# A change to a kernel

A Trainium2 kernel in raw Bass. Each change is traced through the code before it is run; then its result is given, and at the end why.

## The inputs

The reference program's inputs, by name, type and shape:

~~~text
L0_attn_X: float32 [1, 1024, 256]
L0_attn_ln_w: float32 [256]
L0_attn_ln_b: float32 [256]
L0_attn_W_in: float32 [256, 768]
L0_attn_W_out: float32 [256, 256]
L0_ffn_Wg: float32 [8, 256, 256]
L0_ffn_Wu: float32 [8, 256, 256]
L0_ffn_Wd: float32 [8, 256, 256]
L0_ffn_Ga: float32 [2, 256, 64]
L0_ffn_Gb: float32 [2, 64, 256]
L0_ffn_Ua: float32 [2, 256, 64]
L0_ffn_Ub: float32 [2, 64, 256]
L0_ffn_Da: float32 [2, 256, 64]
L0_ffn_Db: float32 [2, 64, 256]
L0_ffn_Wr: float32 [256, 8]
L0_ffn_temperature: float32 [1]
L1_attn_Wq: float32 [256, 2048]
L1_attn_Wk: float32 [256, 2048]
L1_attn_Wv: float32 [256, 2048]
L1_attn_Wb: float32 [256, 16]
L1_attn_bb: float32 [16]
L1_attn_Wg: float32 [256, 2048]
L1_attn_Wo: float32 [2048, 256]
L1_attn_qconv_w: float32 [2048, 4]
L1_attn_qconv_b: float32 [2048]
L1_attn_kconv_w: float32 [2048, 4]
L1_attn_kconv_b: float32 [2048]
L1_attn_qn_w: float32 [128]
L1_attn_qn_b: float32 [128]
L1_attn_kn_w: float32 [128]
L1_attn_kn_b: float32 [128]
L1_ffn_gate_weight: float32 [16, 256]
L1_ffn_gate_up_weights: float32 [16, 352, 256]
L1_ffn_down_weights: float32 [16, 256, 176]
L1_ffn_shared_gate_up: float32 [704, 256]
L1_ffn_shared_down: float32 [256, 352]
~~~

## The kernel

This version passes the check below. Parts that the changes do not touch are left out, as marked.

~~~python
import math
from contextlib import ExitStack
import numpy as np
import concourse.bass as bass
import concourse.mybir as mybir
F32 = mybir.dt.float32
F32R = mybir.dt.float32r
BF16 = mybir.dt.bfloat16
ALU = mybir.AluOpType
ACT = mybir.ActivationFunctionType
AX = mybir.AxisListType.X
P = 128
T = 1024
NT = T // P
D = 256
DK = D // P
HALF = 512
# ... lines 18 to 27 left out
    def sb(self, name, shape, dt=F32):
        return self.ctx.enter_context(self.nc.sbuf_tensor(f"{self.tag}_{name}", shape, dt))
    def ps(self, name, shape, dt=F32):
        return self.ctx.enter_context(self.nc.psum_tensor(f"{self.tag}_{name}", shape, dt))
    def sem(self, name):
        handle = self.ctx.enter_context(self.nc.semaphore(f"{self.tag}_{name}"))
        Scope.used.append(handle.num)
        return handle
# ... lines 36 to 54 left out
    for half in range(2):
        cols = slice(half * HALF, (half + 1) * HALF)
# ... lines 57 to 65 left out
def copy_rows(act, rows, rows_ps, rows_scored, rows_copied):
    for half in range(2):
        cols = slice(half * HALF, (half + 1) * HALF)
        act.wait_ge(rows_scored, half + 1)
        act.activation(rows[:, cols], rows_ps[half], ACT.Copy).then_inc(rows_copied, 1)
class NormTail:
    JOBS = 4
    def __init__(self, s, ident, neg_half, x, acc, parts=None, xT=None, add=None, store=None, y=None, xn=None):
        self.ident, self.neg_half, self.x, self.acc = ident, neg_half, x, acc
        self.parts, self.xT, self.add, self.store = parts, xT, add, store
# ... lines 76 to 97 left out
    def act_x(self, act, j):
# ... lines 99 to 101 left out
        cols = slice(2 * j * P, (2 * j + 2) * P)
        if self.xT is not None:
            act.activation(self.xT[:, :, cols], self.turned[j][:, :, :], ACT.Copy)
        act.activation(self.parts[0][:, :, cols], self.turned[j][:, :, :], ACT.Copy).then_inc(self.high_done, 1)
# ... lines 106 to 121 left out
    def dve_jobs(self, dve, jobs, summed, count):
        both = {j: slice(2 * j, 2 * j + 2) for j in jobs}
# ... lines 124 to 126 left out
        for j in jobs:
            dve.wait_ge(summed, count(j))
# ... lines 129 to 166 left out
def down_norm_block(nc, tag, ident, neg_half, x, sources, w_down=None, w_parts=None, loaded=None, prefetch=None, **tail):
    with Scope(nc, tag) as s:
# ... lines 169 to 179 left out
        groups = [(0, 1), (2, 3)] if long else [(0, 1, 2, 3)]
# ... lines 181 to 186 left out
        with nc.Block() as block:
# ... lines 188 to 208 left out
            def _(act):
                if loaded is not None:
                    act.wait_ge(loaded, 16)
                for u, (h, n) in enumerate(units):
                    if split_w and h == 0 and n % 4 == 0:
                        c, r = chunks[n // 4], rows[n]
                        act.activation(w_parts[0][0:r, c, :], w_down[0:r, c, :], ACT.Copy).then_inc(w_high, 1)
# ... lines 216 to 252 left out
NH, DH = 16, 16
ROT = DH // 2
TERMS = 6
QROWS = TERMS * DH
# ... lines 257 to 259 left out
CW = DH + 1
GROUP = 4
NGROUP = NH // GROUP
SIDE = GROUP * DH
BLOCKS = ((0, 3), (1, 2), (2, 1))
BLOCK_ROWS = [slice(at, at + n * DH) for at, n in ((0, 3), (3 * DH, 2), (5 * DH, 1))]
def attention_block(nc, x, xn, context, ident, identb, neg_half, xT, tables, temps, sources, prefetch):
    x_tiles, ln_w, ln_b, w_in, rope_table = sources
    with Scope(nc, "attn") as s:
# ... lines 269 to 275 stand in the diff
        parts = [s.sb(f"part{b}", [P, 3, T], BF16) for b in range(2)]
        v = s.sb("v", [P, NT, NH, VW])
        stack = [s.sb(f"{m}_stack", [P, NH, T], BF16) for m in "qk"]
        q_stack, k_stack = stack
        row_max = s.sb("row_max", [P, NT, 2])
        whole_max = [s.sb(f"whole_max{b}", [P, NT]) for b in range(2)]
        max_rest = s.sb("max_rest", [P, NT])
# ... lines 283 to 296 stand in the diff
        ps_table = [[ps_q[0], ps_q[1]], [ps_q[2], ps_k[0]]]
        ps_first = [[ps_k[1], ps_k[2]], [ps_k[0], ps_q[2]]]
        ps_ln = ps_k[1][:, 0:2 * DK]
        ps_v = [ps_q[0], ps_q[1], ps_k[1], ps_k[2]]
        sem = s.sem
        const_zeroed, const_ready = sem("const_zeroed"), sem("const_ready")
        x_loaded = [sem(f"x_loaded{j}") for j in range(4)]
        rope_loaded, ln_loaded, first_loaded, rest_loaded, v_loaded = (
            sem(n) for n in ("rope_loaded", "ln_loaded", "first_loaded", "rest_loaded", "v_loaded"))
# ... lines 306 to 308 left out
        shift_ready, rope_ready, table_turned, table_ready = (
            sem(n) for n in ("shift_ready", "rope_ready", "table_turned", "table_ready"))
        w_swapped, projected, v_projected, v_ones, v_copied = (
# ... lines 312 to 334 stand in the diff
            for g in range(SLOTS_ALL * NT):
                kk = g - K_LAG
# ... lines 337 to 339 left out
        def stack_block(eng, h, m, block):
            part, n = BLOCKS[block]
            at = m * SIDE + h % GROUP * DH
            src = parts[h // GROUP % 2][at:at + DH, :, :]
            src = src[:, 0:n, :] if m else src[:, part:part + 1, :].to_broadcast((DH, n, T))
            eng.dma_start(stack[m][BLOCK_ROWS[block], h, :], src).then_inc(stacked[h % 8], 16)
        with nc.Block() as block:
            @block.sync
            def _(sp):
                def stack_head(h):
# ... lines 350 to 355 stand in the diff
                load_x(1)
                load_x(2)
                load_x(3)
                for m in range(2):
                    sp.dma_start(w_qk[:, :, 0, m * SIDE:(m + 1) * SIDE], w_in[:, :, m * D:m * D + SIDE]).then_inc(first_loaded, 16)
                sp.dma_start(w_v[:, :, :], w_in[:, :, 2 * D:3 * D]).then_inc(v_loaded, 16)
                for m in range(2):
                    for k in range(DK):
                        sp.dma_start(w_qk[:, k, 1:NGROUP, m * SIDE:(m + 1) * SIDE],
                                     w_in[:, k, m * D + SIDE:(m + 1) * D].rearrange("p (g d) -> p g d", d=SIDE))\
                            .then_inc(rest_loaded, 16)
# ... lines 367 to 374 stand in the diff
                    other = h + FIRST_STACKED
# ... lines 376 to 381 stand in the diff
            def _(pool):
                one = dict(scalar1=1.0, scalar2=0.0, op0=ALU.mult, op1=ALU.add)
# ... lines 384 to 388 left out
                def rope_tables():
                    rows = [q.rearrange("p c (h d) -> p c h d", d=DH) for q in rope_rows]
                    pool.memset(rope_rows[0].rearrange("p c (h d) -> p (c h) d", d=DH)[:, :, ROT:DH], 1.0)
                    pool.memset(rope_rows[1].rearrange("p c (h d) -> p (c h) d", d=DH)[:, :, ROT:DH], 0.0)
                    pool.memset(half_scale[:, :], 1.0)
                    pool.wait_ge(rope_loaded, 16)
                    cos, sin = (rope[:, :, n, :].rearrange("p c (o j) -> p c o j", o=1).to_broadcast((P, NT, P // DH, ROT // 2))
                                for n in range(2))
                    first, second = (slice(e, ROT - 1 + e, 2) for e in range(2))
                    pool.tensor_scalar(rows[0][:, :, :, first], cos, **one)
                    pool.tensor_scalar(rows[0][:, :, :, second], cos, **one)
                    pool.tensor_scalar(rows[1][:, :, :, first], sin, scalar1=-1.0, scalar2=0.0, op0=ALU.mult, op1=ALU.add)
                    pool.tensor_scalar(rows[1][:, :, :, second], sin, **one)
                    pool.drain()
                    pool.memset(half_scale[0:SIDE, :], DH ** -0.5).then_inc(rope_ready, 1)
# ... lines 404 to 426 stand in the diff
                            pool.wait_ge(stacked[h % 8], 16 * 2 * len(BLOCKS) * (h // 8 + 1))
                    pool.tensor_scalar(high, plain, **one)
                    pool.drain()
                    pool.tensor_tensor(plain, plain, high, ALU.subtract)
                    pool.drain()
                    pool.tensor_scalar(middle, plain, **one)
                    pool.drain()
                    pool.tensor_tensor(low, plain, middle, ALU.subtract).then_inc(prepared, 1)
                    pool.drain()
                def split_maxima(h):
                    whole = whole_max[h % 2][:, :]
# ... lines 438 to 440 left out
                    pool.tensor_scalar(max_tok[:, 0, :], whole, **one)
                    pool.drain()
                    pool.tensor_tensor(max_rest[:, :], whole, max_tok[:, 0, :], ALU.subtract)
                    pool.drain()
                    pool.tensor_scalar(max_tok[:, 1, :], max_rest[:, :], **one)
# ... lines 446 to 451 stand in the diff
                pool.wait_ge(const_zeroed, 1)
                pool.drain()
                for m in (ident, identb):
                    i = pool.affine_select(out=m[:, :], in_=m[:, :], compare_op=ALU.not_equal, fill=1.0,
                                           base=0, pattern=[[-1, P]], channel_multiplier=1)
                i.then_inc(const_ready, 1)
# ... lines 458 to 488 stand in the diff
                def turn_inner(j):
                    pe.wait_ge(inner_ready, j + 1)
                    if j >= 2:
                        pe.wait_ge(xT_ready, j - 1)
                    for c in range(2):
                        for k in range(DK):
# ... lines 495 to 503 stand in the diff
                    pe.wait_ge(xT_ready, 2 * half + 2)
                    if half == 0 and m == 0:
                        pe.wait_ge(first_loaded, 32)
                    if half == 0 and m == 1:
# ... lines 508 to 542 stand in the diff
                        pe.wait_ge(max_copied, slot)
                    pe.transpose(turn_max_ps[0:MROWS * NT, :], max_tok[:, :, :].rearrange("p m c -> p (m c)"), identb[:, :])\
                        .then_inc(max_turned, 1)
                def turn_ctx(h):
                    pe.wait_ge(ctx_copied, h + 1)
                    if h + 3 <= NH:
                        pe.wait_ge(max_copied, h + 3)
                    else:
                        pe.wait_ge(ctx_done, h)
                    for c in range(4):
                        i = pe.transpose(ps_turn[:, c * P:(c + 1) * P], ctx_T[h % 2][:, c * P:(c + 1) * P], ident[:, :])
                    i.then_inc(ctx_turned, 1)
                def score_rows_q(g, b):
# ... lines 556 to 563 stand in the diff
                    pe.matmul(ps_q[n % 3][:, :], q_stack[0:QROWS, h, r * P:(r + 1) * P],
                              k_stack[0:QROWS, h, b * HALF:(b + 1) * HALF], start=True, stop=True).then_inc(scored_q, 1)
# ... lines 566 to 575 left out
                def weigh(w):
# ... lines 577 to 580 left out
                    for odd in range(2):
                        for b in range(2):
                            j = 2 * b + odd
                            i = pe.matmul(ps_ctx[j * VW:(j + 1) * VW, :], v[:, 2 * p + odd, h, :],
# ... lines 585 to 603 stand in the diff
                    if u == U_CTX and 3 <= n:
                        turn_ctx(n - 3)
                    for b in range(2):
                        if g is not None:
                            score_rows_q(g, b)
                        if kk is not None:
# ... lines 610 to 617 stand in the diff
            @block.scalar
            def _(act):
                def copy_table(n, half):
                    act.wait_ge(table_turned, 2 * n + half + 1)
                    act.activation(tables[:, n, half * HALF:(half + 1) * HALF], ps_table[n][half][:, :], ACT.Copy,
                                   scale=half_scale[:, 0:1]).then_inc(table_ready, 1)
                def copy_ln():
                    act.wait_ge(ln_turned, 1)
                    act.activation(inner_wb[:, :, :].rearrange("p n k -> p (n k)"), ps_ln, ACT.Copy).then_inc(ln_copied, 1)
                def copy_xT(j):
                    act.wait_ge(x_turned, j + 1)
                    if j == 0:
                        act.wait_ge(ln_copied, 1)
                    for k in range(DK):
                        i = act.activation(xT[:, k, 2 * j * P:(2 * j + 2) * P], turned[j][:, k, :], ACT.Identity,
                                           scale=inner_wb[:, 0, k:k + 1], bias=inner_wb[:, 1, k:k + 1])
                    i.then_inc(xT_ready, 1)
                def high(half):
                    cols = slice(half * HALF, (half + 1) * HALF)
                    act.wait_ge(rotated, half + 1)
                    act.activation(parts[0][:, 0, cols], temps[half][:, 0, :], ACT.Copy).then_inc(high_done, 1)
                def middle(half):
                    cols = slice(half * HALF, (half + 1) * HALF)
                    act.wait_ge(middle_rest, half + 1)
                    act.activation(parts[0][:, 1, cols], temps[half][:, 1, :], ACT.Copy).then_inc(middle_done, 1)
                def copy_values(n):
                    act.wait_ge(v_projected, n + 1)
                    if n == 0:
                        act.wait_ge(v_ones, 1)
                    for c in range(2):
                        i = act.activation(v[:, 2 * n + c, :, 0:DH],
                                           ps_v[n][:, c * D:(c + 1) * D].rearrange("p (h d) -> p h d", h=NH), ACT.Copy)
                    i.then_inc(v_copied, 1)
                def norm_x(c):
                    if c == 0:
# ... lines 653 to 664 stand in the diff
                    act.activation(max_rows[:, :], turn_max_ps[0:MROWS * NT, :], ACT.Copy).then_inc(max_copied, 1)
                def copy_ctx(h):
                    act.wait_ge(summed, NT // 2 * (h + 1))
# ... lines 668 to 673 stand in the diff
                    for b in range(2):
                        n = 2 * kk + b
# ... lines 676 to 679 left out
                for n, rows in enumerate((ln_w, ln_b)):
                    act.dma_start(ln_rows[n * DK:(n + 1) * DK, :], rows).then_inc(ln_loaded, 16)
                copy_ln()
# ... lines 683 to 690 stand in the diff
                high(0)
                middle(0)
# ... lines 693 to 695 left out
                middle(1)
                act.wait_ge(middle_done, 2)
# ... lines 698 to 705 stand in the diff
                    if u == U_COPY and 2 <= n < NH + 2:
# ... lines 707 to 719 stand in the diff
                    dve.wait_ge(x_loaded[j], 16)
                    tiles = slice(2 * j, 2 * j + 2)
# ... lines 722 to 727 left out
                    dve.tensor_scalar(var[:, tiles, 0], mean_var[:, tiles, 1], EPS, None, ALU.add)
                    dve.tensor_scalar(var[:, tiles, 1], mean_var[:, tiles, 1], 1.0 + EPS, EPS * EPS, ALU.mult, ALU.add)\
                        .then_inc(var_ready, 1)
                def norm(j):
                    dve.wait_ge(rstd_ready, j + 1)
                    for c in (2 * j, 2 * j + 1):
                        i = dve.tensor_scalar(inner[:, c, :], x[:, c, :], mean_var[:, c, 0:1], rstd[:, c, 1:2], ALU.subtract,
                                              ALU.mult)
# ... lines 736 to 743 left out
                def rotate(half):
                    dve.drain()
                    dve.tensor_tensor(temps[half][:, 0, :], temps[half][:, 0, :], temps[half][:, 1, :], ALU.add)\
                        .then_inc(rotated, 1)
# ... lines 748 to 752 left out
                def low(half):
                    cols = slice(half * HALF, (half + 1) * HALF)
                    dve.wait_ge(middle_done, half + 1)
                    dve.tensor_tensor(parts[0][:, 2, cols], temps[half][:, 1, :], parts[0][:, 1, cols], ALU.subtract)\
                        .then_inc(low_done, 1)
                def row_maxima(g):
# ... lines 759 to 764 left out
                    if r == NT - 1:
                        if h >= 2:
                            dve.wait_ge(max_split, h - 1)
                        dve.drain()
                        dve.tensor_tensor(whole_max[h % 2][:, :], row_max[:, :, 0], row_max[:, :, 1], ALU.max)\
# ... lines 770 to 788 stand in the diff
                variance(0)
                variance(1)
# ... lines 791 to 796 left out
                dve.scalar_tensor_tensor(shift[:, :], mean_var[:, :, 0], -1.0, rstd[:, :, 0], ALU.mult, ALU.mult)\
# ... lines 798 to 812 left out
class Tail:
    JOBS = 4
    def __init__(self, s, tag, ident, neg_half, x, xn, x_parts, acc, turned, second_norm=True):
        self.ident, self.neg_half, self.x, self.xn, self.parts = ident, neg_half, x, xn, x_parts
# ... lines 817 to 837 left out
    def minus_mean(self, dve, j, m):
        both = slice(2 * j, 2 * j + 2)
        return dve.scalar_tensor_tensor(self.shift[m][:, both], self.mean_var[m][:, both, 0], -1.0, self.rstd[m][:, both],
                                        ALU.mult, ALU.mult)
    def dve_first(self, dve, j, summed, count):
        dve.wait_ge(summed, count)
        self.variance(dve, j, "first", lambda c: self.acc[j][:, c, :]).then_inc(self.first_var, 1)
    def dve_second(self, dve, j, x_free=None):
# ... lines 846 to 850 left out
            i = dve.scalar_tensor_tensor(self.x[:, t, :], self.acc[j][:, c, :], self.rstd["first"][:, t:t + 1],
                                         self.x[:, t, :], ALU.mult, ALU.add)
# ... lines 853 to 855 left out
        self.variance(dve, j, "second", lambda c: self.x[:, 2 * j + c, :]).then_inc(self.second_var, 1)
    def dve_shift(self, dve, j):
        dve.wait_ge(self.second_rstd, j + 1)
        self.minus_mean(dve, j, "second").then_inc(self.shifted, 1)
    def dve_low(self, dve, j):
        cols = slice(2 * j * P, (2 * j + 2) * P)
# ... lines 862 to 864 left out
    def power(self, pool, j, m):
        both = slice(2 * j, 2 * j + 2)
# ... lines 867 to 870 left out
    def pool_second(self, pool, j):
        pool.wait_ge(self.second_var, j + 1)
        self.power(pool, j, "second").then_inc(self.second_rstd, 1)
# ... lines 874 to 883 left out
    def act_high(self, act, j):
        cols = slice(2 * j * P, (2 * j + 2) * P)
        act.wait_ge(self.x_turned, j + 1)
        act.activation(self.parts[0][:, :, cols], self.turned[j], ACT.Copy).then_inc(self.high_done, 1)
    def pe_turn(self, pe, j, free, count):
        pe.wait_ge(self.xn_ready, j + 1)
        pe.wait_ge(free, count)
# ... lines 891 to 910 left out
def rank_mask(dve, scores, mask, greater, same, earlier, n, top):
    a = scores.shape[1]
    other = scores.rearrange("p a (o j) -> p a o j", o=1).to_broadcast((P, a, n, n))
# ... lines 914 to 928 left out
def golden_block(nc, ident, neg_half, x, xn, context, x_parts, w_outs, experts_raw, weights, lora, earlier, w_dram, prefetch):
# ... lines 930 to 932 left out
    with Scope(nc, "gold") as s:
# ... lines 934 to 964 left out
        sem = s.sem
        ctx_turned, ctx_high_done, ctx_low_done = sem("ctx_turned"), sem("ctx_high_done"), sem("ctx_low_done")
# ... lines 967 to 989 left out
        with nc.Block() as block:
            @block.sync
            def _(sp):
# ... lines 993 to 1010 left out
                sp.dma_start(temp[:, :], temperature.rearrange("(o n) -> o n", o=1).to_broadcast((P, 1))).then_inc(r_loaded, 16)
# ... lines 1012 to 1031 left out
            def _(pe):
                def turn_context(h):
                    for k in range(DK):
# ... lines 1035 to 1037 left out
                        i.then_inc(ctx_turned, 1)
# ... lines 1039 to 1163 left out
            def _(act):
                def split_high(load):
# ... lines 1166 to 1172 left out
                    act.activation(high[load % 2][:, :, :, :], raw_of(load)[:, :, :, :], ACT.Copy).then_inc(w_high, 1)
                def context_high(h):
                    for k in range(DK):
                        act.wait_ge(ctx_turned, 2 * h + k + 1)
                        act.activation(ctx_high[:, k, h * HALF:(h + 1) * HALF], bank[2 * h + k][:, :], ACT.Copy)\
                            .then_inc(ctx_high_done, 1)
                def copy_low_rank():
# ... lines 1180 to 1182 left out
                    act.activation(flat[:, HALF:768], bank[1][:, 0:768 - HALF], ACT.Copy).then_inc(a_copied, 1)
                def copy_product(n):
                    act.wait_ge(producted, n + 1)
                    act.activation(product[n][:, :, :], ps_product[n % 2], ACT.Copy).then_inc(evacuated, 1)
                def copy_rows(done, count, out):
                    for h in range(2):
                        act.wait_ge(done, count(h))
                        act.activation(w_rows[h], rows_ps[h], ACT.Copy).then_inc(out, 1)
# ... lines 1191 to 1195 left out
                def down_part(n):
# ... lines 1197 to 1200 left out
                    act.activation(w_down_high[:, c, :], w_down[:, c, :], ACT.Copy).then_inc(down_high, 1)
# ... lines 1202 to 1275 left out
            def _(dve):
# ... lines 1277 to 1286 left out
                def hidden(u):
# ... lines 1288 to 1292 left out
                    dve.tensor_tensor(mids[:, tiles[u], half * HALF:(half + 1) * HALF], gated[u % 2], ps_up[u % 2][:, :],
                                      ALU.mult).then_inc(up_free, 1)
# ... lines 1295 to 1312 left out
                def router():
                    flat = "p a b -> p (a b)"
                    dve.wait_ge(scored, 1)
                    dve.tensor_scalar(z[:, :, :], logits, inv_temp[:, 0:1], -80.0, ALU.mult, ALU.max).then_inc(z_ready, 1)
# ... lines 1317 to 1416 left out
            def _(pool):
                def add_product(n):
# ... lines 1419 to 1425 left out
                    pool.tensor_tensor(dst, dst, product[n][:, :, :], ALU.add).then_inc(added, 1)
                def weigh(u):
# ... lines 1428 to 1432 left out
                    pool.tensor_tensor(out, out, weight[v % 4][:, :], ALU.mult).then_inc(weighted, 1)
# ... lines 1434 to 1469 left out
class LinearAttention:
    def __init__(self, s, ident, neg_half, w, x_parts, decay_dram, norm_row, norm_col, gated_out, early):
        self.ident, self.neg_half, self.w, self.x_parts = ident, neg_half, w, x_parts
        self.decay_dram, self.norm_row, self.norm_col, self.gated_out = decay_dram, norm_row, norm_col, gated_out
        self.wq, self.wk, self.wv, self.taps, self.wb, self.bias = early
        sb, ps, sem = s.sb, s.ps, s.sem
# ... lines 1476 to 1478 left out
        self.conv = [sb(f"conv_{m}", [P, T]) for m in "qk"]
        self.stats = [sb(f"stats_{m}", [P, NT, 6]) for m in "qk"]
        self.mean_var = [sb(f"mean_var_{m}", [P, NT, 2]) for m in "qk"]
        self.var_eps = [sb(f"var_eps_{m}", [P, NT]) for m in "qk"]
        self.rstd = [sb(f"rstd_{m}", [P, NT]) for m in "qk"]
        self.k_shift = sb("k_shift", [P, NT])
        self.normed = [sb(f"normed_{m}", [P, NT, HD]) for m in "qk"]
# ... lines 1486 to 1523 left out
        self.v_copied, self.v_dec_done, self.g_acted = sem("v_copied"), sem("v_dec_done"), sem("g_acted")
# ... lines 1525 to 1583 left out
    def pe(self, pe):
        xp, pair, tiled = self.x_parts, self.pair, self.tiled
        def project(weights, out, done):
            for half in range(2):
                cols = slice(half * HALF, (half + 1) * HALF)
                for k in range(DK):
                    i = matmul3(pe, out[:, cols], [q[:, k, :] for q in weights], [q[:, k, cols] for q in xp],
                                k == 0, k == DK - 1)
            i.then_inc(done, 1)
# ... lines 1593 to 1649 left out
        def project_gate(h):
            pe.wait_ge(self.g_split, h + 1)
            if h + 1 < LH:
                pe.wait_ge(self.v_copied, h + 2)
# ... lines 1654 to 1656 left out
        def project_v(j):
# ... lines 1658 to 1661 left out
            elif j == 1:
                pe.wait_ge(self.v_copied, 1)
# ... lines 1664 to 1721 left out
    def act(self, act):
        def high(m, src, done):
            act.activation(self.parts[m][0][:, :, :], src[:, :, :], ACT.Copy).then_inc(done, 1)
# ... lines 1725 to 1797 left out
        def copy_v(j):
# ... lines 1799 to 1803 left out
            act.activation(self.v_rows[p % 2][:, 4 * half:4 * half + 4, :, :].rearrange("p c m d -> p (c m d)"),
                           self.pair[0][:, :], ACT.Copy).then_inc(self.v_copied, 1)
# ... lines 1806 to 1841 left out
    def dve(self, dve):
# ... lines 1843 to 1864 left out
        def shift_k(h):
# ... lines 1866 to 1868 left out
            dve.scalar_tensor_tensor(self.k_shift[:, :], self.mean_var[1][:, :, 0], -1.0, self.rstd[1][:, :], ALU.mult,
                                     ALU.mult).then_inc(self.shift_ready, 1)
# ... lines 1871 to 1903 left out
        def variances(h, m, pair, rowed, rstd, var):
# ... lines 1905 to 1913 left out
            dve.tensor_scalar(self.var_eps[m][:, :], self.mean_var[m][:, :, 1], EPS, None, ALU.add).then_inc(var, 1)
# ... lines 1915 to 1942 left out
    def pool(self, pool):
        def low(m, src, high, done, count):
            pool.wait_ge(high, count)
# ... lines 1946 to 1957 left out
        def decay_q(h):
# ... lines 1959 to 1961 left out
            pool.tensor_tensor(q, q, self.q_T[:, :], ALU.mult).then_inc(self.q_dec_done, 1)
        def rows_k(h):
# ... lines 1964 to 1969 left out
            pool.tensor_tensor(self.k_rows[:, :, :], self.k_rows[:, :, :], rows[1], ALU.add).then_inc(self.k_rows_done, 1)
        def decay_v(h):
            pool.wait_ge(self.mix_exped, h + 1)
            pool.wait_ge(self.v_copied, h // 2 * 2 + 2)
# ... lines 1974 to 2033 left out
SLOTS = 3
RSLOTS = 3
class TopRouter:
    def __init__(self, s, ident, gate_weight, earlier, x_parts, w_dram, scratch):
        self.ident, self.gate_weight, self.earlier, self.x_parts, self.w_dram = ident, gate_weight, earlier, x_parts, w_dram
# ... lines 2039 to 2053 left out
    def sp_start(self, sp):
        sp.dma_start(self.gw[:, :], self.gate_weight).then_inc(self.loaded, 16)
        sp.dma_start(self.order[:, :, :], self.earlier.rearrange("(o a) b -> o a b", o=1).to_broadcast((P, NX, NX)))\
            .then_inc(self.loaded, 16)
# ... lines 2058 to 2061 left out
    def pe_start(self, pe):
        pe.wait_ge(self.loaded, 32)
# ... lines 2064 to 2083 left out
    def dve(self, dve):
        w, total = self.w[:, :, :], self.total[:, :]
        dve.wait_ge(self.loaded, 32)
# ... lines 2087 to 2102 left out
        dve.tensor_tensor(w, w, self.mask[:, :, :], ALU.mult).then_inc(self.w_ready, 1)
def glu_block(nc, tag, ident, x_parts, mids, down_T, base, groups, tiles, loads, routing, router=None):
    N = len(tiles)
    B = 1 if router else 2
    with Scope(nc, tag) as s:
# ... lines 2108 to 2120 left out
        loaded = [s.sem(f"loaded{b}") for b in range(SLOTS)]
# ... lines 2122 to 2145 left out
        with nc.Block() as block:
            @block.sync
            def _(sp):
                def weights(g, n, first):
# ... lines 2150 to 2153 left out
                    for what, rows, src in loads(g, n):
                        dst = {"gate": natural[n % SLOTS][rows, 0, :], "up": natural[n % SLOTS][rows, 1, :],
                               "down": down[n % SLOTS][:, :, rows]}[what]
                        sp.dma_start(dst, src).then_inc(loaded[n % SLOTS], 16)
                def group(g, first):
# ... lines 2159 to 2173 left out
            def _(pe):
                def turn(g, n, first):
                    at = g * N + n
                    rows = tiles[n]
                    pe.wait_ge(loaded[n % SLOTS], w_group[n % SLOTS] * g + w_upto[n])
# ... lines 2179 to 2190 left out
                def group(g, first):
# ... lines 2192 to 2209 left out
                if router:
                    pe.wait_ge(gate_taken, 2 * N * groups)
                    router.pe_end(pe)
            @block.scalar
            def _(act):
# ... lines 2215 to 2232 left out
                def group(g, first):
# ... lines 2234 to 2252 left out
            def _(dve):
# ... lines 2254 to 2265 left out
                def group(g, first):
# ... lines 2267 to 2280 left out
            def _(pool):
# ... lines 2282 to 2304 left out
                def group(g, first):
# ... lines 2306 to 2344 left out
def network(nc, a, rope_table, earlier_table, out):
# ... lines 2346 to 2355 left out
    with Scope(nc, "net") as net:
        ident = net.sb("ident", [P, P])
# ... lines 2358 to 2360 left out
        with Scope(nc, "early") as early:
# ... lines 2362 to 2364 left out
            lin_wq, lin_wk = ([early.sb(f"lin_w_{m}{b}", [P, DK, HD]) for b in range(2)] for m in "qk")
# ... lines 2366 to 2387 left out
            with Scope(nc, "s0") as s:
# ... lines 2389 to 2392 left out
                context = s.sb("context", [P, NT, D])
# ... lines 2394 to 2401 left out
                attention_block(
                    nc, x, xn, context, ident, identb, neg_half, xT=x_parts_raw[0], tables=x_parts_raw[1],
                    temps=[r[0][:, :, :, :].rearrange("p m k f -> p m (k f)") for r in ring],
# ... lines 2405 to 2413 left out
            with Scope(nc, "s2") as s:
# ... lines 2415 to 2422 left out
                down_norm_block(nc, "out2", ident, neg_half, x, [gated[:, k, :] for k in range(LH)], w_down=w_o,
                                loaded=w_o_loaded, parts=x_parts)
# ... lines 2425 to 2466 left out
~~~

## The check

Each version is built for the chip and then run in the instruction-level simulator with its race detector on. The run must end, and the outputs must be finite and agree with the reference within bounds. A version can fail by a data race, a semaphore race, a deadlock, NaN or inf, wrong values, a read of memory that it has not written, or a refusal by the build. The simulator fills memory that was never written with NaN and refuses most reads of bytes that still belong to an earlier tile.

## Change 1, to the kernel above

~~~diff
--- before.py
+++ after.py
@@ -269,7 +269,7 @@
         ln_rows, inner_wb = s.sb("ln_rows", [2 * DK, P]), s.sb("inner_wb", [P, 2, DK])
         rope = s.sb("rope", [P, NT, 2, ROT // 2])
         half_scale = s.sb("half_scale", [P, 1])
-        w_qk, w_swap = (s.sb(f"w_{n}", [P, DK, NGROUP, 2 * SIDE]) for n in ("qk", "swap"))
+        w_qk, w_swap = s.sb("w_qk", [P, DK, NGROUP, 2 * SIDE]), s.sb("w_swap", [P, DK, 2 * SIDE])
         w_v = s.sb("w_v", [P, DK, D])
         stats, mean_var = s.sb("stats", [P, NT, 6]), s.sb("mean_var", [P, NT, 2])
         var, rstd, shift = s.sb("var", [P, NT, 2]), s.sb("rstd", [P, NT, 2]), s.sb("shift", [P, NT])
@@ -283,14 +283,13 @@
         max_tok, max_rows = s.sb("max_tok", [P, MROWS, NT], BF16), s.sb("max_rows", [MROWS * NT, P], BF16)
         probs = s.sb("probs", [P, PB, T])
         ctx_T = [s.sb(f"ctx_T{b}", [P, HALF]) for b in range(2)]
-        whole = s.sb("whole", [P, 4, 2, CW])
-        inv = s.sb("inv", [P, 4, 2])
+        whole, inv = s.sb("whole", [P, 2, 4, 2, CW]), s.sb("inv", [P, 2, 4, 2])
         ps_q = [s.ps(f"rows_q{b}", [P, HALF]) for b in range(3)]
         ps_k = [s.ps(f"rows_k{b}", [P, HALF]) for b in range(3)]
         ps_ctx = s.ps("ctx", [P, HALF])
         ps_turn = s.ps("turn", [P, HALF])
         turn_max_ps = ps_turn[:, 0:64].bitcast(BF16)
-        piece_ps = ps_turn[:, 256:512]
+        piece_ps = ps_turn[:, 0:HALF // 2]
         inner = probs[:, 0:2, :].rearrange("p a (c d) -> p (a c) d", d=D)
         rope_rows = [probs[:, 2 + n, :].rearrange("p (c d) -> p c d", c=NT) for n in range(2)]
         turned = [b[:, :].rearrange("p (k t) -> p k t", k=DK) for b in (ps_ctx, ps_turn, ps_ctx, ps_turn)]
@@ -312,23 +311,25 @@
             sem(n) for n in ("w_swapped", "projected", "v_projected", "v_ones", "v_copied"))
         rotated, high_done, middle_rest, middle_done, low_done = (
             sem(n) for n in ("rotated", "high_done", "middle_rest", "middle_done", "low_done"))
-        pieced, piece_copied, prepared = sem("pieced"), sem("piece_copied"), sem("prepared")
+        pieced, piece_copied, prepared = (sem(n) for n in ("pieced", "piece_copied", "prepared"))
+        swapped = [sem(f"swapped{half}") for half in range(2)]
         stacked = [sem(f"stacked{b}") for b in range(8)]
         scored_q, maxed, whole_ready = sem("scored_q"), sem("maxed"), sem("whole_ready")
         max_split, max_turned, max_copied, max_stacked = (
             sem(n) for n in ("max_split", "max_turned", "max_copied", "max_stacked"))
         scored_k, exped = sem("scored_k"), sem("exped")
         summed, ctx_copied = sem("summed"), sem("ctx_copied")
-        ctx_turned, ctx_done = sem("ctx_turned"), sem("ctx_done")
+        ctx_turned, ctx_halved, ctx_done, inverted, normed = (
+            sem(n) for n in ("ctx_turned", "ctx_halved", "ctx_done", "inverted", "normed"))
         UNITS = NT * NH
         K_LAG, W_LAG = 13, 2
         U_MAX, U_CTX, U_COPY = 2, 3, 7
         SLOTS_ALL = NH + 2
-        PIECES = ((0, 0), (0, 4), (2, 4), (3, 4), (7, 4), (8, 4))
-        PREPARED_AFTER = {0: 1, 2: 2, 3: 3, 7: 4, 8: 5}
-        PIECE_AT = {first + r: (n, r) for n, first in enumerate(a * NT + u for a, u in PIECES) for r in range(4)}
+        PIECES = ((0, 0), (0, 2), (2, 5), (3, 5), (7, 5), (8, 5))
+        PREPARED_AFTER = {0: 0, 1: 1, 2: 2, 3: 3, 7: 4, 8: 5}
+        SWAPPED_AFTER = {1: 2, 2: 3, 6: 4, 7: 5}
+        PIECE_AT = {first + r: (n, r) for n, first in enumerate(a * NT + u for a, u in PIECES) for r in range(2)}
         PIECED_SLOT = {a: n for n, (a, u) in enumerate(PIECES)}
-        VALUES_AT = {1: 2, 2: 3}
         FIRST_STACKED = 3
         PREFETCH_AFTER = 14
         def units():
@@ -350,6 +351,10 @@
                     for n in range(len(BLOCKS)):
                         for m in range(2):
                             stack_block(sp, h, m, n)
+                def swap(n):
+                    sp.wait_ge(piece_copied, 2 * (n + 1))
+                    for e in range(2):
+                        sp.dma_start(temps[n % 2][e:P:2, 1, :], temps[n % 2][1 - e:P:2, 0, :]).then_inc(swapped[n % 2], 16)
                 def load_x(j):
                     sp.dma_start(x[:, 2 * j:2 * j + 2, :], x_tiles[:, 2 * j:2 * j + 2, :]).then_inc(x_loaded[j], 16)
                 load_x(0)
@@ -367,8 +372,11 @@
                 for n, done in enumerate((high_done, middle_done, low_done)):
                     sp.wait_ge(done, 2)
                     stack_block(sp, 0, 0, n)
-                for h in range(1, GROUP):
-                    stack_head(h)
+                stack_head(1)
+                swap(0)
+                swap(1)
+                stack_head(2)
+                stack_head(3)
                 for h in range(NH):
                     sp.wait_ge(max_copied, h + 1)
                     sp.dma_start(q_stack[QROWS:QROWS + MROWS, h, :], max_rows[:, :]).then_inc(max_stacked, 16)
@@ -376,6 +384,8 @@
                     if GROUP <= other < NH:
                         sp.wait_ge(prepared, 2 * (other // GROUP))
                         stack_head(other)
+                    if h in SWAPPED_AFTER:
+                        swap(SWAPPED_AFTER[h])
                     if h == PREFETCH_AFTER:
                         prefetch(sp)
             @block.gpsimd
@@ -404,23 +414,25 @@
                 def minus_ones(n):
                     value = float(np.uint32(0xBF80BF80).view(np.float32))
                     pool.memset(k_stack[QROWS:P, 4 * n:4 * n + 4, :].rearrange("p a b -> p (a b)").bitcast(F32), value)
-                def swap_weights(loaded, count, k, groups):
-                    pool.wait_ge(loaded, count)
-                    w, swapped = (q[:, k, groups, :].rearrange("p g (h d) -> p (g h) d", d=DH) for q in (w_qk, w_swap))
-                    first, second = (slice(e, ROT - 1 + e, 2) for e in range(2))
-                    pool.tensor_scalar(swapped[:, :, first], w[:, :, second], **one)
-                    pool.tensor_scalar(swapped[:, :, second], w[:, :, first], **one)
-                    pool.tensor_scalar(swapped[:, :, ROT:DH], w[:, :, ROT:DH], **one).then_inc(w_swapped, 1)
+                def swap_weights():
+                    pool.wait_ge(first_loaded, 32)
+                    for k in range(DK):
+                        w, out = (q.rearrange("p (h d) -> p h d", d=DH) for q in (w_qk[:, k, 0, :], w_swap[:, k, :]))
+                        first, second = (slice(e, ROT - 1 + e, 2) for e in range(2))
+                        pool.tensor_scalar(out[:, :, first], w[:, :, second], **one)
+                        pool.tensor_scalar(out[:, :, second], w[:, :, first], **one)
+                        pool.tensor_scalar(out[:, :, ROT:DH], w[:, :, ROT:DH], **one).then_inc(w_swapped, 1)
                 def prepare(n):
                     group, half = 1 + n // 2, n % 2
                     cols = slice(half * HALF, (half + 1) * HALF)
-                    plain, swapped = temps[half][:, 0, :], temps[half][:, 1, :]
+                    plain, other = temps[half][:, 0, :], temps[half][:, 1, :]
                     high, middle, low = (parts[group % 2][:, q, cols] for q in range(3))
-                    pool.wait_ge(piece_copied, 4 * (n + 1))
+                    pool.wait_ge(piece_copied, 2 * (n + 1))
+                    pool.wait_ge(swapped[half], 32 * (n // 2 + 1))
                     pool.tensor_tensor(plain, plain, tables[:, 0, cols], ALU.mult)
-                    pool.tensor_tensor(swapped, swapped, tables[:, 1, cols], ALU.mult)
+                    pool.tensor_tensor(other, other, tables[:, 1, cols], ALU.mult)
                     pool.drain()
-                    pool.tensor_tensor(plain, plain, swapped, ALU.add)
+                    pool.tensor_tensor(plain, plain, other, ALU.add)
                     pool.drain()
                     if group >= 2 and half == 0:
                         for h in range(GROUP * (group - 2), GROUP * (group - 1)):
@@ -446,6 +458,11 @@
                     pool.drain()
                     pool.tensor_tensor(max_tok[:, 2, :], max_rest[:, :], max_tok[:, 1, :], ALU.subtract)\
                         .then_inc(max_split, 1)
+                def weigh_ctx(h):
+                    pool.wait_ge(inverted, h + 1)
+                    out = context[:, :, h * DH:(h + 1) * DH].rearrange("p (b c) d -> p c b d", b=2)
+                    weights = inv[:, h % 2, :, :].rearrange("p c (b o) -> p c b o", o=1).to_broadcast((P, 4, 2, DH))
+                    pool.tensor_tensor(out, whole[:, h % 2, :, :, 0:DH], weights, ALU.mult).then_inc(normed, 1)
                 pool.memset(ident[:, :], 0.0)
                 pool.memset(identb[:, :], 0.0)
                 pool.memset(neg_half[:, :], -0.5).then_inc(const_zeroed, 1)
@@ -458,31 +475,30 @@
                 rope_tables()
                 power(0)
                 power(1)
-                for k in range(DK):
-                    swap_weights(first_loaded, 32, k, slice(0, 1))
+                swap_weights()
                 power(2)
                 power(3)
-                for k in range(DK):
-                    swap_weights(rest_loaded, 64, k, slice(1, NGROUP))
                 pool.drain()
                 for n in range(4):
                     minus_ones(n)
                 pool.drain()
-                prepare(0)
                 for h in range(NH):
                     split_maxima(h)
+                    if h >= 2:
+                        weigh_ctx(h - 2)
                     if h in PREPARED_AFTER:
                         prepare(PREPARED_AFTER[h])
+                weigh_ctx(NH - 2)
+                weigh_ctx(NH - 1)
             @block.tensor
             def _(pe):
-                def turn_table(n):
-                    if n == 0:
+                def turn_table(n, half):
+                    if n == 0 and half == 0:
                         pe.wait_ge(const_ready, 1)
                         pe.wait_ge(rope_ready, 1)
-                    for c in range(NT):
-                        i = pe.transpose(ps_table[n][c // 4][:, c % 4 * P:(c % 4 + 1) * P], rope_rows[n][:, c, :], ident[:, :])
-                        if c % 4 == 3:
-                            i.then_inc(table_turned, 1)
+                    for c in range(4):
+                        i = pe.transpose(ps_table[n][half][:, c * P:(c + 1) * P], rope_rows[n][:, 4 * half + c, :], ident[:, :])
+                    i.then_inc(table_turned, 1)
                 def turn_ln():
                     pe.wait_ge(ln_loaded, 32)
                     pe.transpose(ps_ln, ln_rows[:, :], ident[0:2 * DK, 0:2 * DK]).then_inc(ln_turned, 1)
@@ -495,9 +511,9 @@
                             i = pe.transpose(turned[j][:, k, c * P:(c + 1) * P], inner[:, 2 * j + c, k * P:(k + 1) * P],
                                              ident[:, :])
                     i.then_inc(x_turned, 1)
-                def project(out, w, group, cols):
+                def project(out, w, cols):
                     for k in range(DK):
-                        i = pe.matmul(out, w[:, k, group, :], xT[:, k, cols], start=(k == 0),
+                        i = pe.matmul(out, w[:, k, :], xT[:, k, cols], start=(k == 0),
                                       stop=(k == DK - 1))
                     return i
                 def project_first(half, m):
@@ -508,35 +524,35 @@
                         pe.wait_ge(w_swapped, DK)
                     if half == 1 and m == 0:
                         pe.wait_ge(table_ready, 4)
-                    project(ps_first[half][m][:, :], (w_qk, w_swap)[m], 0, slice(half * HALF, (half + 1) * HALF))\
+                    project(ps_first[half][m][:, :], (w_qk[:, :, 0, :], w_swap)[m], slice(half * HALF, (half + 1) * HALF))\
                         .then_inc(projected, 1)
                 def project_values(n):
                     pe.wait_ge(v_loaded, 16)
+                    if n >= 2:
+                        pe.wait_ge(rotated, 1)
                     for c in range(2):
                         for k in range(DK):
                             i = pe.matmul(ps_v[n][:, c * D:(c + 1) * D], xT[:, k, (2 * n + c) * P:(2 * n + c + 1) * P],
                                           w_v[:, k, :], start=(k == 0), stop=(k == DK - 1))
                     i.then_inc(v_projected, 1)
                 def project_piece(n, r):
-                    first = n % 2 * HALF + r * P
+                    first = n % 2 * HALF + r * HALF // 2
                     slot = PIECES[n][0]
-                    if r >= 1 or n == 1:
-                        pe.wait_ge(piece_copied, 4 * n + r)
+                    if r == 1 or n == 1:
+                        pe.wait_ge(piece_copied, 2 * n + r)
                     elif n == 0:
                         pe.wait_ge(xT_ready, 4)
-                        pe.wait_ge(w_swapped, 2 * DK)
                         pe.wait_ge(rest_loaded, 64)
                     elif slot >= 3:
                         pe.wait_ge(ctx_done, slot - 2)
                     else:
                         pe.wait_ge(max_copied, slot)
-                    project(piece_ps[:, 0:P], w_qk, 1 + n // 2, slice(first, first + P))
-                    project(piece_ps[:, P:2 * P], w_swap, 1 + n // 2, slice(first, first + P)).then_inc(pieced, 1)
+                    project(piece_ps, w_qk[:, :, 1 + n // 2, :], slice(first, first + HALF // 2)).then_inc(pieced, 1)
                 def turn_max(h):
                     slot = h
                     pe.wait_ge(max_split, h + 1)
                     if slot in PIECED_SLOT:
-                        pe.wait_ge(piece_copied, 4 * PIECED_SLOT[slot] + 4)
+                        pe.wait_ge(piece_copied, 2 * PIECED_SLOT[slot] + 2)
                     elif slot >= 3:
                         pe.wait_ge(ctx_done, slot - 2)
                     else:
@@ -556,8 +572,8 @@
                     h, r = divmod(g, NT)
                     if r == 0 and b == 0:
                         pe.wait_ge(stacked[h % 8], 16 * 2 * len(BLOCKS) * (h // 8 + 1))
-                    if g == 0 and b == 0:
-                        pe.wait_ge(v_copied, 2)
+                    if g == 0:
+                        pe.wait_ge(v_copied, b + 1)
                     n = 2 * g + b
                     if n >= 3:
                         pe.wait_ge(maxed, n - 2)
@@ -585,19 +601,21 @@
                                           probs[:, (2 * w + odd) % PB, b * HALF:(b + 1) * HALF],
                                           start=(p == 0), stop=(p == NT // 2 - 1))
                     i.then_inc(summed, 1)
-                turn_table(0)
+                turn_table(0, 0)
+                turn_table(0, 1)
                 turn_ln()
                 turn_inner(0)
-                turn_table(1)
+                turn_table(1, 0)
                 turn_inner(1)
+                turn_table(1, 1)
                 project_first(0, 0)
                 turn_inner(2)
                 turn_inner(3)
                 project_first(0, 1)
                 project_first(1, 0)
                 project_first(1, 1)
-                project_values(0)
-                project_values(1)
+                for n in range(4):
+                    project_values(n)
                 for n, u, g, kk, w in units():
                     if u == U_MAX and 1 <= n <= NH:
                         turn_max(n - 1)
@@ -610,8 +628,6 @@
                             score_rows_k(kk, b)
                     if n * NT + u in PIECE_AT:
                         project_piece(*PIECE_AT[n * NT + u])
-                    if g in VALUES_AT:
-                        project_values(VALUES_AT[g])
                     if w is not None:
                         weigh(w)
                 turn_ctx(NH - 1)
@@ -653,12 +669,12 @@
                         act.wait_ge(shift_ready, 1)
                     act.activation(xn[:, c, :], x[:, c, :], ACT.Identity, scale=rstd[:, c, 0:1], bias=shift[:, c:c + 1])
                 def copy_piece(n, r):
-                    act.wait_ge(pieced, 4 * n + r + 1)
+                    act.wait_ge(pieced, 2 * n + r + 1)
                     if n < 2:
                         act.wait_ge(low_done, n + 1)
                     else:
                         act.wait_ge(prepared, n - 1)
-                    act.activation(temps[n % 2][:, :, r * P:(r + 1) * P], piece_ps.rearrange("p (m t) -> p m t", m=2), ACT.Copy)\
+                    act.activation(temps[n % 2][:, 0, r * HALF // 2:(r + 1) * HALF // 2], piece_ps, ACT.Copy)\
                         .then_inc(piece_copied, 1)
                 def copy_max(h):
                     act.wait_ge(max_turned, h + 1)
@@ -668,6 +684,12 @@
                     if h >= 2:
                         act.wait_ge(ctx_turned, h - 1)
                     act.activation(ctx_T[h % 2][:, :], ps_ctx[:, :], ACT.Copy).then_inc(ctx_copied, 1)
+                def half_ctx(h):
+                    act.wait_ge(ctx_turned, h + 1)
+                    if h >= 2:
+                        act.wait_ge(normed, h - 1)
+                    view = ps_turn[:, :].rearrange("p (c b o w) -> p c b o w", c=4, b=2, o=2)
+                    act.activation(whole[:, h % 2, :, :, :], view[:, :, :, 0, 0:CW], ACT.Copy).then_inc(ctx_halved, 1)
                 def exp(kk):
                     if kk >= PB:
                         act.wait_ge(summed, (kk - PB) // 2 + 1)
@@ -683,8 +705,8 @@
                 copy_table(0, 0)
                 copy_xT(0)
                 copy_table(0, 1)
+                copy_xT(1)
                 copy_table(1, 0)
-                copy_xT(1)
                 copy_table(1, 1)
                 copy_xT(2)
                 copy_xT(3)
@@ -698,8 +720,8 @@
                 stack_block(act, 0, 1, 1)
                 act.wait_ge(low_done, 2)
                 stack_block(act, 0, 1, 0)
-                copy_values(0)
-                copy_values(1)
+                for n in range(4):
+                    copy_values(n)
                 for n, u, g, kk, w in units():
                     if u == U_MAX and 1 <= n <= NH:
                         copy_max(n - 1)
@@ -707,13 +729,13 @@
                         copy_ctx(n - 2)
                     if kk is not None:
                         exp(kk)
+                    if u == U_CTX and 3 <= n:
+                        half_ctx(n - 3)
                     if n * NT + u in PIECE_AT:
                         copy_piece(*PIECE_AT[n * NT + u])
-                    if g in VALUES_AT:
-                        copy_values(VALUES_AT[g])
-                    if n == 1 and u < 4:
-                        norm_x(2 * u)
-                        norm_x(2 * u + 1)
+                    if n == 0:
+                        norm_x(u)
+                half_ctx(NH - 1)
             @block.vector
             def _(dve):
                 def variance(j):
@@ -770,19 +792,12 @@
                             .then_inc(whole_ready, 1)
                         dve.drain()
                 def norm_ctx(h):
-                    dve.wait_ge(ctx_turned, h + 1)
+                    view = ps_turn[:, :].rearrange("p (c b o w) -> p c b o w", c=4, b=2, o=2)
+                    both = whole[:, h % 2, :, :, :]
+                    dve.wait_ge(ctx_halved, h + 1)
+                    dve.tensor_tensor(both, both, view[:, :, :, 1, 0:CW], ALU.add).then_inc(ctx_done, 1)
                     dve.drain()
-                    view = ps_turn[:, :].rearrange("p (c b o w) -> p c b o w", c=4, b=2, o=2)
-                    dve.tensor_copy(whole[:, :, :, :], view[:, :, :, 0, 0:CW])
-                    dve.drain()
-                    dve.tensor_tensor(whole[:, :, :, :], whole[:, :, :, :], view[:, :, :, 1, 0:CW], ALU.add)\
-                        .then_inc(ctx_done, 1)
-                    dve.drain()
-                    dve.reciprocal(inv[:, :, :], whole[:, :, :, DH])
-                    dve.drain()
-                    out = context[:, :, h * DH:(h + 1) * DH].rearrange("p (b c) d -> p c b d", b=2)
-                    weights = inv[:, :, :].rearrange("p c (b o) -> p c b o", o=1).to_broadcast((P, 4, 2, DH))
-                    dve.tensor_tensor(out, whole[:, :, :, 0:DH], weights, ALU.mult)
+                    dve.reciprocal(inv[:, h % 2, :, :], both[:, :, :, DH]).then_inc(inverted, 1)
                 dve.memset(v[:, :, :, DH:VW].rearrange("p a b c -> p (a b) c"), 0.0)
                 dve.drain()
                 dve.memset(v[:, :, :, DH:DH + 1].rearrange("p a b c -> p (a b) c"), 1.0).then_inc(v_ones, 1)
~~~

### Trace

1. Hunks in order.
- `w_swap` shrinks to `[P, DK, 128]`. `whole` and `inv` gain a leading pair. `piece_ps` moves to columns 0:256 of `ps_turn`.
- New semaphores are `swapped[0..1]`, `ctx_halved`, `inverted` and `normed`. Pieces become 6 x 2 of 256 columns, and `PREPARED_AFTER` and `SWAPPED_AFTER` are set.
- SP gets `swap(n)`, two DMAs between partitions of `temps`.
- Pool: `swap_weights` covers group 0 only, `prepare` waits on `swapped`, and `weigh_ctx` is new.
- PE: table turns are split, all four `project_values` come early, and pieces use one projection.
- ACT: copies are reordered, `half_ctx` is new, and `norm_x` moves to slot 0.
- DVE: `norm_ctx` keeps only the add and the reciprocal.

2. Space: `w_swap` drops from 4096 to 1024 bytes per partition. `whole` grows by 544 bytes and `inv` by 32. The sum falls.

3. Swap arithmetic. The old weights exchanged columns 0/1, 2/3, 4/5 and 6/7 of each head and copied 8..15 unchanged. The new DMA writes `temps[..][e:P:2, 1, :]` from `[1 - e:P:2, 0, :]`, so partitions 2i and 2i+1 trade places over all 128. Partition m*64 + 16h + d has the parity of d, so rows 0..7 match. Rows 8..15 now get a neighbour instead of themselves, but the sine rows there are `memset(... ROT:DH], 0.0)`, so the product is 0. The sign (-sin on even rows) still fits. The partition step of 2 sits in dim 0 of a DMA. The Trainium skill's one-row rule for dim 0 (SBUF page) names the compute engines, and its DMA rule forbids partition steps only in later dims.

4. Are temps ordered around the swap? For n=0, ACT `copy_piece(0, r)` waits `low_done` 1, so DVE has finished reading `temps[0][:, 1]`. Row 0 is written in 0:256 and 256:512. SP waits `piece_copied` 2 and posts 32 on `swapped[0]`. `prepare(0)` waits `swapped[0]` 32 before writing `plain` in place. For n=2, ACT waits `prepared` 1, which follows that wait, and SP waits `piece_copied` 6. The next pair of DMAs starts only after the 32 was consumed, and the wait is then 64. For n=5, SP waits 12 and Pool waits `swapped[1]` 96. Only full counts are waited for, as the DMA page of the Trainium skill asks. Both conflicts and mixed counts are closed.

5. Can SP's new waits stall the pipeline? Pieces fall at units 0,1; 2,3; 21,22; 29,30; 61,62; 69,70. `swap(0)` and `swap(1)` need `piece_copied` 2 and 4, from slot 0, which reads only head 0's stack. Heads 2 and 3 follow in time for slots 2 and 3. At h=1 SP sends the maxima for head 1, waits `prepared` 2, stacks head 4, then `swap(2)` waits 6 (slot 2, u=6). Head 2's maxima are copied in slot 3 u=2 and wanted in slot 3 u=5, so SP is free by then. `swap(4)` at h=6 waits 10 (slot 7 u=6), and head 7's rows are wanted in slot 8 u=5. `swap(5)` at h=7 waits 12 (slot 8 u=6), before head 8's maxima in slot 9. No cycle forms.

6. Pool chain. `prepare(0)` comes after `split_maxima(0)` (end of slot 0). `copy_piece(2)` in slot 2 needs `prepared` 1, which Pool can give in slot 1. At h=2 Pool waits `inverted` 1, from slot 3 u=3, then runs `prepare(2)`. `copy_piece(3)` in slot 3 u=5 needs `prepared` 2, given at h=1. `prepare(4)` at h=7 waits for the stacks of heads 4..7, the last issued by SP at h=4. `stack_head(12)` at h=9 waits `prepared` 6, given after h=8. All are reachable.

7. `ps_turn` now holds pieces in the same columns as `turn_max_ps`. Slot 0: `xT_ready` 4 frees the bank, then each piece waits for the previous copy (1, 2, 3). `turn_max(0)` waits `piece_copied` 4. Piece 2 waits `max_copied` 2, the copy from slot 2 u=2. Piece 3 follows `turn_ctx(0)` and waits `ctx_done` 1. That increment is on the DVE add, which waited for ACT's `ctx_halved`, so both readers are finished. `turn_max(3)` waits `piece_copied` 8. For slot 7, `ctx_done` 5 covers `turn_ctx(4)`. ACT and DVE read the bank in turn, so no collision is seen.

8. `whole` and `inv` in pairs. `half_ctx(2)` overwrites half 0 after `normed` 1, meaning `weigh_ctx(0)` is done; that op waited `inverted` 1, so the reciprocal has read too. `inv` half 0 is rewritten by DVE after `ctx_halved` 3, itself behind `normed` 1. The add and reciprocal are separated by `dve.drain()`. The last trip: `half_ctx(15)` waits `normed` 14, which `weigh_ctx(13)` supplies at Pool's h=15. Pool's two closing calls take `inverted` 15 and 16. Pool operands are all SBUF, and shapes are [P,4,2,16] on all sides.

9. Does DVE waiting for ACT close a loop at u=3? ACT runs `exp(8n-10)` before `half_ctx(n-3)`. That needs PE's key scores of this unit, the last of which comes after `score_rows_q(g, 1)` waiting `maxed` 2g-1. Maxima through g-1 give 2g if each half increments once, so DVE need not have processed g. Where exactly DVE calls `norm_ctx` is left out. Either side of `row_maxima(g)` in that unit works.

10. Early values. `ps_v[0]` and `ps_v[1]` were tables, freed by `table_ready` 4. `ps_v[2]` and `[3]` are `ps_k[1]` and `[2]`, the half 0 projections. `rotated` 1 is on an add after a drain behind the products, so those reads are over. Query scores into `ps_q[0]` and `[1]` wait `v_copied` 1 and 2. Key scores into `ps_k[1]` come at unit 13. ACT's FIFO has copied values 3 before any `copy_piece`, and PE waits for `piece_copied` 1 at unit 1. The bank is free.

11. Table turns: PE order (0,0), (0,1), (1,0), (1,1) matches counts 1..4. ACT moves `copy_xT(1)` ahead of `copy_table(1, 0)`, and PE issues `turn_inner(1)` without needing that table copy. `w_swapped` reaches DK = 2 for `project_first(0, 1)`. `rest_loaded` 64 equals four DMAs. The dropped second wait belonged to removed increments.

12. `norm_x(u)` in slot 0 covers 0..7 once and waits `shift_ready`, whose producer precedes DVE's main loop. Where `xn` lives is left out; nothing printed shares it.

13. Weighing: every followed access closes. The riskiest new one is the swap DMA reading row 0 of `temps` while Pool would overwrite it in place, closed by `pool.wait_ge(swapped[half], 32 * (n // 2 + 1))`. The residual risk is the unseen DVE loop. The forecast is that the version should pass.

Verdict before the run: it passes the check (chance of passing: 86 in 100).

### Result

The version passed the check. It also gave the right result on a Trainium2 chip.

## Why change 1 passed

A near version failed with a semaphore race:

~~~text
SemaphoreRace: Pool (I-283) waits for semaphore $139 attn_swapped >= 32, which can be met by SP (I-76) (incremented it to 16), SP (I-77) (incremented it to 32) and also by SP (I-79) (incremented it to 48), SP (I-80) (incremented it to 64): on hardware the wait may pass after either.
~~~

From that version to this one:

~~~diff
--- before.py
+++ after.py
@@ -312,5 +312,6 @@
         rotated, high_done, middle_rest, middle_done, low_done = (
             sem(n) for n in ("rotated", "high_done", "middle_rest", "middle_done", "low_done"))
-        pieced, piece_copied, swapped, prepared = (sem(n) for n in ("pieced", "piece_copied", "swapped", "prepared"))
+        pieced, piece_copied, prepared = (sem(n) for n in ("pieced", "piece_copied", "prepared"))
+        swapped = [sem(f"swapped{half}") for half in range(2)]
         stacked = [sem(f"stacked{b}") for b in range(8)]
         scored_q, maxed, whole_ready = sem("scored_q"), sem("maxed"), sem("whole_ready")
@@ -354,5 +355,5 @@
                     sp.wait_ge(piece_copied, 2 * (n + 1))
                     for e in range(2):
-                        sp.dma_start(temps[n % 2][e:P:2, 1, :], temps[n % 2][1 - e:P:2, 0, :]).then_inc(swapped, 16)
+                        sp.dma_start(temps[n % 2][e:P:2, 1, :], temps[n % 2][1 - e:P:2, 0, :]).then_inc(swapped[n % 2], 16)
                 def load_x(j):
                     sp.dma_start(x[:, 2 * j:2 * j + 2, :], x_tiles[:, 2 * j:2 * j + 2, :]).then_inc(x_loaded[j], 16)
@@ -428,5 +429,5 @@
                     high, middle, low = (parts[group % 2][:, q, cols] for q in range(3))
                     pool.wait_ge(piece_copied, 2 * (n + 1))
-                    pool.wait_ge(swapped, 32 * (n + 1))
+                    pool.wait_ge(swapped[half], 32 * (n // 2 + 1))
                     pool.tensor_tensor(plain, plain, tables[:, 0, cols], ALU.mult)
                     pool.tensor_tensor(other, other, tables[:, 1, cols], ALU.mult)
~~~

The place that could break most easily is the pair of swap DMAs feeding `prepare`. SP runs `swap(0)` and `swap(1)` one after the other, waiting only for `piece_copied` 2 and 4, so all four DMAs can be in flight together. `swapped[n % 2]` gives each half its own count, and `pool.wait_ge(swapped[half], 32 * (n // 2 + 1))` asks for everything posted to it so far. A third pair cannot mix in. `swap(2)` needs `piece_copied` 6, ACT's `copy_piece(2, r)` first waits for `prepared` 1, and that follows Pool's wait for `swapped[0]` 32.

The near version used one `swapped` and `32 * (n + 1)`. Its message names the Pool wait for 32, which I-76 and I-77 (likely `swap(0)`) or I-79 and I-80 (likely `swap(1)`) can meet. Pool could then multiply `temps[0]` before its exchanged rows had landed, and also change `plain` while a DMA still read it. The deciding rule is in the message. The Trainium skill's DMA page agrees: a DMA's engines finish independently, so two DMAs in flight on one semaphore can fill each other's count, and each in-flight slot needs its own. Each pair still shares one semaphore, but only their joint total is awaited. The near version's effect on a chip was not run.

The trace in hindsight. The forecast was right. Step 4 decided it: `copy_piece(2, r)` waits `prepared` 1, SP waits 6, and Pool then waits 64 on `swapped[0]`; for n=5 the counts are 12 and 96, all as recounted. It did not say what a single semaphore would do for `swap(0)` and `swap(1)`, but its reason covers that. Step 5 skipped `swap(3)`, which waits for 8 from slot 3 u=6, before head 3's maxima are wanted in slot 4 u=5.

Step 9 rested on DVE's left-out loop, step 10 partly on DVE's left-out products, and step 12 on where `xn` lives. The simulator pass settles these doubts for the simulator; the chip run separately shows a right result there.

To carry over. When a change makes DMAs feed alternating buffers, check whether the next buffer's DMAs can start with no order after the consumer's wait on the first and none after the completion of the first buffer's DMAs. If so, and the consumer waits for one buffer's DMAs without the other's, each buffer needs its own semaphore, and the wait must ask for all that was posted to it.
